# A change to a kernel

A Trainium2 kernel in raw Bass. Each change is traced through the code before it is run; then its result is given, and at the end why.

## The inputs

From the reference program:

~~~python
kernel_name = 'mk_gnn_resnorm_d2_gnn_r64_d0ba09'
~~~

The reference program's inputs, by name, type and shape:

~~~text
x: float32 [100000, 64]
src: int32 [25000]
dst: int32 [25000]
edge_type_32: int32 [25000]
L0_gnn_Wl0: float32 [128, 64]
L0_gnn_Wr0: float32 [128, 64]
L0_gnn_b0: float32 [128]
L0_gnn_Wl1: float32 [128, 128]
L0_gnn_Wr1: float32 [128, 128]
L0_gnn_b1: float32 [128]
L0_gnn_Wl2: float32 [64, 128]
L0_gnn_Wr2: float32 [64, 128]
L0_gnn_b2: float32 [64]
L0_gnn_g0: float32 [128]
L0_gnn_be0: float32 [128]
L0_gnn_g1: float32 [128]
L0_gnn_be1: float32 [128]
L1_gnn_basis: float32 [30, 64, 64]
L1_gnn_coeff: float32 [32, 30]
L1_gnn_self_weight: float32 [64, 64]
L1_gnn_bias: float32 [64]
~~~

## The kernel

This version passes the check below. Parts that the changes do not touch are left out, as marked.

~~~python
from contextlib import ExitStack
import concourse.bass as bass
import concourse.mybir as mybir
ALU = mybir.AluOpType
ACT = mybir.ActivationFunctionType
AX = mybir.AxisListType
F32 = mybir.dt.float32
I32 = mybir.dt.int32
P = 128
N_NODES = 100000
N_EDGES = 25000
IN = 64
HID = 128
OUT = 64
N_REL = 32
# ... lines 16 to 18 left out
E_GROUPS = -(-N_EDGES // GROUP)
E_TILES = E_GROUPS * J
E_ROWS = E_TILES * P
ZERO_ROW = E_ROWS
HALF = E_TILES // 2
# ... lines 24 to 28 left out
PAD_DST = 1 << 23
# ... lines 30 to 32 left out
def at(ap, g):
# ... lines 34 to 38 left out
    return ap[bass.ds(g, 1)].rearrange(f"z {spaced} -> (z {names[0]}) {rest}")
def cols(ap, start, n):
    return ap[:, bass.ds(start, n)] if not isinstance(start, int) else ap[:, start:start + n]
def later(slot, turn, k, ring):
    return (slot + k) % ring, turn + (slot + k) // ring
def loop(eng, n, unroll, body):
    turns = n // unroll
    if turns > 1:
        with eng.Fori(0, turns) as turn:
            for slot in range(unroll):
                body(turn * unroll + slot, slot, turn)
        first = turns * unroll
    else:
        first = 0
    for g in range(first, n):
        body(g, g % unroll, g // unroll)
def tools(nc, ctx, block):
    sems = []
    def clear():
        nc.clear_and_free_semaphores(sems)
        nc.all_engine_barrier()
    ctx.callback(clear)
    def sb(name, shape, dt=F32):
        return ctx.enter_context(nc.sbuf_tensor(f"{block}_{name}", shape, dt))
    def psum(name, banks=1):
        return ctx.enter_context(nc.psum_tensor(f"{block}_{name}", [P, 512] if banks == 1 else [P, banks, 512], F32))
    def sem(name):
        sems.append(nc.alloc_semaphore(f"{block}_{name}"))
        return sems[-1]
    def ring(name, n=2):
        return [sem(f"{name}{i}") for i in range(n)]
    return sb, psum, sem, ring
# ... lines 71 to 73 left out
        turn = k + first // unroll
        for slot in range(unroll):
# ... lines 76 to 78 left out
class Steps:
    def __init__(self, eng, sem, base=0):
        self.eng, self.sem, self.base, self.n = eng, sem, base, 0
    def did(self, instruction):
        instruction.then_inc(self.sem, 1)
        self.n += 1
        return self.base + self.n
    def settle(self):
        self.eng.wait_ge(self.sem, self.base + self.n)
class RunSums:
    def __init__(self, makers, dst_rows, dst_col, prev_last, width):
        sb, psum, sem, ring = makers
        self.dst_rows, self.dst_col, self.prev_last, self.width = dst_rows, dst_col, prev_last, width
        self.dst_tile = sb("run_dst_tile", [P, 2, GROUP], I32)
# ... lines 93 to 95 left out
        self.sums = psum("run_sums", 2)
# ... lines 97 to 101 left out
    def load(self, eng, g, slot):
        row = self.dst_rows[g:g + 1] if isinstance(g, int) else self.dst_rows[bass.ds(g, 1)]
        eng.dma_start(self.dst_tile[:, slot, :], row.rearrange("a c -> (a c)").partition_broadcast(P))\
# ... lines 105 to 107 left out
    def select(self, eng, g, slot, turn):
        eng.wait_ge(self.loaded[slot], 16 * turn + 16)
        tile = self.dst_tile[:, slot, :].rearrange("p (j c) -> p j c", j=J)
        for to, col in ((self.S, self.dst_col), (self.Q, self.prev_last)):
            eng.tensor_tensor(to[:, slot], tile, cols(col, g * J, J).unsqueeze(2).to_broadcast([P, J, P]),
                              ALU.is_equal).then_inc(self.selected, 1)
# ... lines 114 to 126 left out
    def scale(self, eng, g, j, to, weight_col):
        eng.wait_ge(self.copied, g * J + j + 2)
        eng.activation(to, self.kept[:, j % 2, 0:to.shape[-1]], ACT.Copy,
                       scale=cols(weight_col, g * J + j, 1)).then_inc(self.scaled, 1)
def gnn_program(nc, x, src, dst, edge_type_32, Wl0, Wr0, b0, Wl1, Wr1, b1, Wl2, Wr2, b2,
                g0, be0, g1, be1, basis, coeff, self_weight, bias, out):
# ... lines 133 to 139 stand in the diff
    agg1 = scratch("agg1", [E_ROWS + 1, HID])
    agg2 = scratch("agg2", [E_ROWS + 1, OUT])
    h0_src = scratch("h0_src", [E_GROUPS, P, GROUP])
    h0_dst = scratch("h0_dst", [E_GROUPS, P, GROUP])
    h1_dst = scratch("h1_dst", [E_GROUPS, P, GROUP])
    u_src = scratch("u_src", [E_GROUPS, P, J * OUT])
    u_dst = scratch("u_dst", [E_GROUPS, P, J * OUT])
    x1_by_rel = scratch("x1_by_rel", [R_TILES * P, OUT])
    msg_by_rel = scratch("msg_by_rel", [R_TILES * P, OUT])
    rel_weights = scratch("rel_weights", [N_REL, IN, OUT])
    def grouped(a, width):
        return a[0:E_ROWS].rearrange("(g p j) f -> g p (j f)", p=P, j=J)
    slot_home = scratch("slot_home", [P, E_TILES], I32)
    rel_home = scratch("rel_home", [P, E_TILES], I32)
# ... lines 154 to 161 stand in the diff
        ident = keep("ident", [P, P])
        ones = keep("ones", [P, P])
        src_col = keep("src_col", [P, E_TILES])
        dst_col = keep("dst_col", [P, E_TILES])
        typ_col = keep("typ_col", [P, E_TILES])
# ... lines 167 to 169 left out
        slot_idx = keep("slot_idx", [P, E_TILES], I32)
        rel_pos = keep("rel_pos", [P, E_TILES], I32)
        out_idx = keep("out_idx", [P, E_TILES], I32)
# ... lines 173 to 191 left out
        with ExitStack() as ctx:
            sb, psum, sem, ring = makers = tools(nc, ctx, "layout")
            rows_i = sb("rows_i", [HALF, 4, 2, P], I32)
            rows_f = sb("rows_f", [HALF, 4, 2, P])
# ... lines 196 to 200 left out
            basis_sb = sb("basis_sb", [N_BASES, IN * OUT])
            rw_sb = sb("rw_sb", [N_REL, IN * OUT])
            zeros = sb("zeros", [P, 2048])
            rsel = sb("rsel", [P, 4])
            idT = sb("idT", [IN, P])
# ... lines 206 to 218 stand in the diff
                eng.iota(rsel[:, 0:1].bitcast(I32), [[0, 1]], base=0, channel_multiplier=1).then_inc(s_pool, 1)
                eng.wait_ge(s_pool, 2)
                eng.affine_select(out=ident[:], in_=ident[:], compare_op=ALU.not_equal, fill=1.0,
# ... lines 222 to 234 stand in the diff
                             (w2raw[:, 0, :], Wl2), (w2raw[:, 1, :], Wr2), (ws_sb[:], self_weight),
                             (coeff_sb[:], coeff), (basis_sb[:], basis.rearrange("b i o -> b (i o)")),
                             (Ws2[0:IN, 0:OUT], self_weight), (Ws2[IN:P, OUT:], self_weight),
                             (b2_pair[0:IN], b2.rearrange("(p a) -> p a", a=1)),
                             (b2_pair[IN:P], b2.rearrange("(p a) -> p a", a=1)),
                             (b2_row[:], b2.partition_broadcast(P)), (bias_row[:], bias.partition_broadcast(P)),
                             (G0, g0.rearrange("(p a) -> p a", a=1)), (BE0, be0.rearrange("(p a) -> p a", a=1)),
# ... lines 242 to 255 stand in the diff
                width, n = flat.shape[1], 0
                for c in range(0, width, 2048):
                    w = min(2048, width - c)
                    eng.dma_start(flat[:, c:c + w], zeros[:, 0:w]).then_inc(s_zeroed, 16)
# ... lines 260 to 265 left out
            def _(eng):
                t = Steps(eng, s_pe)
                eng.wait_ge(s_const, 1)
                eng.wait_ge(s_weights, 16 * 23)
                for n in range(4):
                    t.did(eng.transpose(p[0][:, n * P:(n + 1) * P], wraw[:, n, :], ident[:]))
                t.did(eng.transpose(p[1][:, 0:P], wraw[:, 4, :], ident[:]))
# ... lines 273 to 279 stand in the diff
                                            ident[0:HALF, 0:HALF]))
                eng.wait_ge(s_dve, 8)
                for c in range(8):
                    if c >= 2:
                        eng.wait_ge(s_rw, c - 1)
                    t.did(eng.matmul(p[6 + c % 2][0:N_REL, :], coeffT[:], basis_sb[:, c * 512:(c + 1) * 512],
                                     start=True, stop=True))
                eng.wait_ge(s_dve, 13)
                t.did(eng.matmul(p[0][:, 0:OUT], idT[:], ws_sb[:], start=True, stop=True))
                t.did(eng.transpose(p[1][0:OUT, 0:P], U_h[:, 0:OUT], ident[:]))
                eng.wait_ge(s_dve, 14)
# ... lines 291 to 306 stand in the diff
                    t.did(eng.tensor_copy(w[:], p[0][:, n * P:(n + 1) * P]))
                t.did(eng.tensor_copy(Wl1T[:], p[1][:, 0:P]))
                t.did(eng.tensor_copy(W2_msg[:], p[1][:, P:2 * P]))
                t.did(eng.tensor_copy(coeffT[:], p[1][0:N_BASES, 256:256 + N_REL]))
                t.did(eng.tensor_reduce(mean_c[:, 0:1], p[1][:, P + OUT:2 * P], AX.X, ALU.add))
                t.settle()
                t.did(eng.tensor_scalar(mean_c[:, 0:1], mean_c[:, 0:1], -1.0 / OUT, None, ALU.mult))
# ... lines 314 to 321 left out
                for h in range(2):
                    q = slice(h * IN, (h + 1) * IN)
# ... lines 324 to 327 left out
                for h in range(2):
                    q = slice(h * IN, (h + 1) * IN)
# ... lines 330 to 332 left out
                t.did(eng.tensor_reduce(mean_c[:, 1:2], U_h[:, OUT:], AX.X, ALU.add))
                for h in range(2):
                    q = slice(h * IN, (h + 1) * IN)
                    t.did(eng.tensor_reduce(mean_c[q, 2:3], U_x[q, h * P + OUT:(h + 1) * P], AX.X, ALU.add))
                t.did(eng.tensor_reduce(mean_c[:, 3:4], bias_row[:], AX.X, ALU.add))
                t.settle()
                t.did(eng.tensor_scalar(mean_c[:], mean_c[:], -1.0 / OUT, None, ALU.mult))
                t.settle()
                t.did(eng.tensor_scalar(U_h[:, OUT:], U_h[:, OUT:], mean_c[:, 1:2], None, ALU.add))
                for h in range(2):
                    q = slice(h * IN, (h + 1) * IN)
# ... lines 344 to 350 left out
                t.did(eng.tensor_copy(rsel[:, 1:2], rsel[:, 0:1].bitcast(I32)))
                t.settle()
                t.did(eng.tensor_tensor(last_col[:], dst_col[:], p[5][:, 0:E_TILES], ALU.not_equal))
                t.did(eng.tensor_scalar(prev_last[:], dst_col[:], float(N_NODES), None, ALU.is_lt))
                t.did(eng.tensor_scalar(is_127[:], rsel[:, 1:2], float(P - 1), None, ALU.is_equal))
                t.settle()
                t.did(eng.tensor_tensor(last_col[:], last_col[:], prev_last[:], ALU.mult))
                t.settle()
                t.did(eng.memset(prev_last[:, 0:1], -1.0))
                t.did(eng.tensor_scalar(prev_last[:, 1:], dst_col[:, 0:E_TILES - 1], 1.0, is_127[:],
                                        ALU.add, ALU.mult))
                t.settle()
                t.did(eng.tensor_scalar(prev_last[:, 1:], prev_last[:, 1:], -1.0, None, ALU.add))
                t.did(eng.tensor_scalar(weight_col[:], dst_col[:], -float(PAD_DST), None, ALU.add))
                t.settle()
                t.did(eng.tensor_tensor(weight_col[:], weight_col[:], last_col[:], ALU.mult))
                t.settle()
                t.did(eng.tensor_scalar(out_idx[:], weight_col[:], float(PAD_DST), None, ALU.add))
                t.settle()
            @block.scalar
            def _(eng):
                for c in range(8):
                    eng.wait_ge(s_pe, 17 + c)
                    eng.activation(rw_sb[:, c * 512:(c + 1) * 512], p[6 + c % 2][0:N_REL, :], ACT.Copy).then_inc(s_rw, 1)
        RING = 4
        DRING = 8
        with ExitStack() as ctx:
            sb, psum, sem, ring = makers = tools(nc, ctx, "lookup")
            xd = sb("xd", [P, DRING, J * IN])
            xg = sb("xg", [P, RING, J * IN])
            tab = sb("tab", [P, RING, J, P], I32)
            idx = sb("idx", [P, 3, RING, J], I32)
# ... lines 383 to 385 left out
            tile_i = sb("tile_i", [P, 2, E_TILES], I32)
# ... lines 387 to 389 left out
            junk = sb("junk", [P, J, E_TILES])
            number = sb("number", [P, P])
            match = sb("match", [P, 2, J, P])
            before = sb("before", [P, P])
            sel_row = sb("sel_row", [P, P])
            ramp = sb("ramp", [P, R_TILES], I32)
# ... lines 396 to 398 left out
            count = sb("count", [P, N_REL, E_TILES])
            upto = sb("upto", [P, N_REL, E_TILES])
            rel = sb("rel", [P, 8, N_REL])
            rel_i = sb("rel_i", [P, N_REL], I32)
            part_id = sb("part_id", [P, 2], I32)
# ... lines 404 to 406 left out
            weight_row = sb("weight_row", [P, R_TILES // 2], I32)
            xsum = sb("xsum", [P, IN])
            zero = sb("zero", [P, 256])
            pGram = psum("pGram")
            pSum = psum("pSum")
            pFirst = psum("pFirst")
            pRel = psum("pRel", 4)
# ... lines 414 to 423 left out
            s_count, s_hit = sem("s_count"), sem("s_hit")
            s_slots, s_homes = sem("s_slots"), sem("s_homes")
            block = ctx.enter_context(nc.Block())
            x_dense = x[0:D_GROUPS * GROUP].rearrange("(g p q) f -> g p (q f)", p=P, q=J)
            x_tail = x[D_GROUPS * GROUP:N_NODES].rearrange("(p q) f -> p (q f)", q=J)
            hot_flat, within_flat, count_flat = (a[:].rearrange("p r t -> p (r t)") for a in (hot, within, count))
# ... lines 430 to 432 left out
            def _(eng):
                def load(g, slot, turn):
                    eng.wait_ge(d_free, g + 1)
                    eng.dma_start(xd[:, slot, :], at(x_dense, g)).then_inc(d_loaded[slot], 16)
                loop(eng, D_GROUPS, DRING, load)
                eng.wait_ge(d_free, D_GROUPS + 1)
                slot = D_GROUPS % DRING
                eng.dma_start(xd[0:TAIL_P, slot, :], x_tail).then_inc(d_loaded[slot], 16)
                eng.dma_start(out_home, out_idx[:]).then_inc(s_homes, 16)
                eng.wait_ge(s_slots, 1)
                eng.dma_start(rel_home, rel_pos[:]).then_inc(s_homes, 16)
                eng.dma_start(weight_home, weight_row[:]).then_inc(s_homes, 16)
                eng.dma_start(slot_home, slot_idx[:]).then_inc(s_homes, 16)
                eng.wait_ge(s_homes, 64)
            @block.gpsimd
            def _(eng):
                eng.iota(ramp[:], [[1, R_TILES]], base=0, channel_multiplier=0).then_inc(s_const, 1)
                eng.memset(before[:], 0.0).then_inc(s_const, 1)
                for h in range(2):
                    eng.iota(part_id[:, h:h + 1], [[0, 1]], base=-IN * h, channel_multiplier=1).then_inc(s_const, 1)
                eng.wait_ge(s_const, 4)
                eng.affine_select(out=before[:], in_=before[:], compare_op=ALU.is_ge, fill=1.0,
                                  base=0, pattern=[[-1, P]], channel_multiplier=1).then_inc(s_const, 1)
                for w in range(2):
                    def gather_x(g, slot, turn, w=w):
                        eng.wait_ge(idx_ready[w], g + 1)
                        eng.sem_inc(s_begun, 1)
                        for j in range(J):
                            eng.indirect_dma_start(
                                xg[:, slot, j * IN:(j + 1) * IN], None, x,
                                bass.IndirectOffsetOnAxis(ap=idx[:, w, slot, j:j + 1], axis=0)).then_inc(got[w][slot], 16)
                    loop(eng, E_GROUPS, RING, gather_x)
                def gather_dst(g, slot, turn):
                    eng.wait_ge(idx_ready[2], g + 1)
                    eng.sem_inc(s_begun, 1)
                    for j in range(J):
                        eng.indirect_dma_start(
                            tab[:, slot, j, :], None, dst_table,
                            bass.IndirectOffsetOnAxis(ap=idx[:, 2, slot, j:j + 1], axis=0)).then_inc(got[2][slot], 16)
                loop(eng, E_GROUPS, RING, gather_dst)
            @block.scalar
            def _(eng):
                for slot in range(RING):
                    eng.sem_inc(kept[0][slot], 16)
                for w, column, home in ((0, src_col, x_src), (1, dst_in, x_dst)):
# ... lines 478 to 483 left out
                    def stage(g, slot, w=w, column=column):
                        eng.activation(idx[:, w, slot, :], cols(column, g * J, J), ACT.Copy).then_inc(idx_ready[w], 1)
# ... lines 486 to 495 left out
                    loop(eng, E_GROUPS - 2, RING, both)
# ... lines 497 to 499 left out
                def stage_tile(g, slot, turn):
                    eng.wait_ge(s_matched, g + 1)
                    eng.activation(idx[:, 2, slot, :], cols(tile_of, g * J, J), ACT.Copy).then_inc(idx_ready[2], 1)
                loop(eng, E_GROUPS, RING, stage_tile)
# ... lines 504 to 506 left out
            def _(eng):
                eng.wait_ge(s_dve, 3)
                eng.matmul(pFirst[:, 0:E_TILES], sel_row[:], dst_col[:], start=True, stop=True).then_inc(s_first, 1)
                eng.matmul(pGram[0:IN, 0:IN], zero[:, 0:IN], zero[:, 0:IN], start=True, stop=False)
                eng.matmul(pSum[:, 0:J * IN], zero[:, 0:P], zero[:], start=True, stop=False)
                eng.sem_inc(d_free, DRING)
                def add(g, slot, turn, p=P, last=False):
                    eng.wait_ge(d_loaded[slot], 16 * turn + 16)
                    for q in range(J):
                        rows = xd[0:p, slot, q * IN:(q + 1) * IN]
                        eng.matmul(pGram[0:IN, 0:IN], rows, rows, start=False, stop=last and q == J - 1)
                    eng.matmul(pSum[:, 0:J * IN], ones[0:p, :], xd[0:p, slot, :], start=False,
                               stop=last).then_inc(d_free, 1)
                loop(eng, D_GROUPS, DRING, add)
                add(D_GROUPS, D_GROUPS % DRING, D_GROUPS // DRING, TAIL_P, True)
                eng.wait_ge(s_hot, 1)
                eng.wait_ge(s_const, 5)
                for n, (c, w) in enumerate(CHUNKS):
                    if n >= 2:
                        eng.wait_ge(s_rel_got, 2 * (n - 1))
                    eng.matmul(pRel[:, n % 2, 0:w], before[:], hot_flat[:, c:c + w], start=True, stop=True).then_inc(s_rel, 1)
                    eng.matmul(pRel[:, 2 + n % 2, 0:w], ones[:], hot_flat[:, c:c + w], start=True, stop=True).then_inc(s_rel, 1)
            @block.vector
            def _(eng):
# ... lines 531 to 534 left out
                t.did(eng.tensor_scalar(sel_row[:], sel_row[:], ident[:, 0:1], None, ALU.mult))
# ... lines 536 to 543 left out
                def below(g, slot, turn):
                    for j in range(J):
                        eng.wait_ge(s_count, g * J + j + 1)
                        eng.tensor_scalar(junk[:, j, :], tile_first[:], cols(src_col, g * J + j, 1), 0.0,
                                          ALU.is_le, ALU.add, accum_out=cols(tile_of, g * J + j, 1)).then_inc(s_count, 1)
                eng.sem_inc(s_count, J)
                loop(eng, E_GROUPS, 1, below)
                eng.wait_ge(s_count, J + E_TILES)
# ... lines 552 to 555 left out
                relid = ramp_f[:, 0:N_REL].unsqueeze(2).to_broadcast([P, N_REL, E_TILES])
                eng.tensor_tensor(hot[:], typ_col[:].unsqueeze(1).to_broadcast([P, N_REL, E_TILES]), relid,
                                  ALU.is_equal).then_inc(s_hot, 1)
                for n, (c, w) in enumerate(CHUNKS):
# ... lines 560 to 565 left out
                t.did(eng.tensor_tensor_scan(upto_flat, ones[:, 0:1].to_broadcast([P, WIDTH]), count_flat, 0.0,
                                             ALU.mult, ALU.add))
# ... lines 568 to 583 left out
                t.did(eng.tensor_tensor_scan(pends, ones[:, 0:N_REL], size, 0.0, ALU.mult, ALU.add))
# ... lines 585 to 588 left out
                t.did(eng.tensor_tensor(upto[:], upto[:], count[:], ALU.subtract))
# ... lines 590 to 592 left out
                t.did(eng.tensor_tensor(within[:], within[:], shift.unsqueeze(2).to_broadcast([P, N_REL, E_TILES]), ALU.add))
                t.settle()
                t.did(eng.tensor_tensor(within[:], within[:], hot[:], ALU.mult))
                t.settle()
                t.did(eng.tensor_reduce(hit[:], within[:].rearrange("p r t -> p t r"), AX.X, ALU.add))
                t.settle()
                t.did(eng.tensor_copy(rel_pos[:], hit[:]))
                t.did(eng.tensor_scalar(ramp_f[:], ramp_f[:], float(P), None, ALU.mult))
                t.settle()
                for h in range(2):
                    part = slice(h * R_TILES // 2, (h + 1) * R_TILES // 2)
                    shape = [P, R_TILES // 2, N_REL]
                    t.did(eng.tensor_tensor(cmp[:], pends.unsqueeze(1).to_broadcast(shape),
                                            ramp_f[:, part].unsqueeze(2).to_broadcast(shape), ALU.is_le))
                    t.settle()
                    t.did(eng.tensor_reduce(rel_of[:, part], cmp[:], AX.X, ALU.add))
                    t.settle()
                t.did(eng.tensor_scalar(rel_of[:], rel_of[:], float(N_REL - 1), float(IN), ALU.min, ALU.mult))
                t.did(eng.tensor_copy(rel_start[:], part_id[:]))
                t.settle()
                for h in range(2):
                    q = slice(h * IN, (h + 1) * IN)
# ... lines 615 to 617 left out
                def search(g, slot, turn):
                    eng.wait_ge(got[2][slot], 16 * J * turn + 16 * J)
                    for j in range(J):
                        ins = eng.scalar_tensor_tensor(match[:, slot % 2, j, :], tab[:, slot, j, :],
                                                       cols(src_col, g * J + j, 1), number[:], ALU.is_equal, ALU.mult)
                    ins.then_inc(s_matched, 1)
                    eng.wait_ge(s_matched, g + 1 + RING)
                    eng.tensor_reduce(cols(hit, g * J, J), match[:, slot % 2, :, :], AX.X, ALU.max).then_inc(s_hit, 1)
                eng.wait_ge(s_dve, before_search)
                loop(eng, E_GROUPS, RING, search)
# ... lines 628 to 631 left out
                t.did(eng.tensor_scalar(less[:], hit[:], 0.0, None, ALU.is_gt))
                t.settle()
                t.did(eng.tensor_copy(tile_f[:], tile_i[:]))
                t.did(eng.tensor_scalar(hit[:], hit[:], -1.0, float(J), ALU.add, ALU.mult))
# ... lines 636 to 642 left out
                t.did(eng.tensor_tensor(hit[:], hit[:], less[:], ALU.mult))
# ... lines 644 to 647 left out
                t.did(eng.tensor_reduce(xsum[:], pSum[:, 0:J * IN].rearrange("p (q f) -> p f q", q=J), AX.X, ALU.add))
                t.settle()
                t.did(eng.tensor_tensor(xsum[0:IN], xsum[0:IN], ident[0:IN, 0:IN], ALU.mult))
                t.settle()
                t.did(eng.tensor_reduce(zsum[0:IN], xsum[0:IN], AX.X, ALU.add))
                t.settle()
        dst_rows = dst_flat[0:E_ROWS].rearrange("(g c) -> g c", c=GROUP)
        with ExitStack() as ctx:
            sb, psum, sem, ring = makers = tools(nc, ctx, "agg0")
            runs = RunSums(makers, dst_rows, dst_col, prev_last, IN + 1)
            xs = sb("xs", [P, 2, J, IN + 1])
            Z = sb("Z", [P, 2, J, P + 1])
# ... lines 660 to 662 left out
            pZ = psum("pZ")
            pBN = psum("pBN")
# ... lines 665 to 669 left out
            block = ctx.enter_context(nc.Block())
            @block.sync
            def _(eng):
                def load(g, slot):
                    runs.load(eng, g, slot)
                    eng.dma_start(xs[:, slot, :, 0:IN], at(x_src, g).rearrange("p (j f) -> p j f", j=J))\
                        .then_inc(z_loaded[slot], 16)
                    eng.dma_start(Z[:, slot, :, 0:IN], at(x_dst, g).rearrange("p (j f) -> p j f", j=J))\
                        .then_inc(z_loaded[slot], 16)
                def store(g, slot):
                    eng.wait_ge(runs.scaled, J * g + J + 2)
                    eng.dma_start(at(agg0_g, g).rearrange("p (j f) -> p j f", j=J), Z[:, slot, :, IN:P])\
                        .then_inc(z_stored[slot], 16)
                def both(g, slot, turn):
                    store(g, slot)
                    eng.wait_ge(s_gram, g + 1)
                    load(g + 2, slot)
                load(0, 0)
                load(1, 1)
                loop(eng, E_GROUPS - 2, 2, both)
                for g in range(E_GROUPS - 2, E_GROUPS):
                    store(g, g % 2)
                for slot in range(2):
                    eng.wait_ge(z_stored[slot], 16 * len(range(slot, E_GROUPS, 2)) + 16)
            @block.tensor
            def _(eng):
                eng.wait_ge(s_ones, 3)
                eng.matmul(pZ[:, 0:P + 1], wy[:, 0:P], wy[:], start=True, stop=False)
                def group(g, slot, turn, last=False):
                    def gram_of(j):
                        eng.wait_ge(runs.scaled, g * J + j + 3)
                        rows = Z[:, slot, j, :]
                        return eng.matmul(pZ[:, 0:P + 1], rows[:, 0:P], rows, start=False, stop=last and j == J - 1)
# ... lines 703 to 708 left out
                loop(eng, E_GROUPS - 1, 2, group)
# ... lines 710 to 718 left out
            def _(eng):
                for slot in range(2):
                    eng.sem_inc(z_stored[slot], 16)
                eng.sem_inc(runs.scaled, 2)
                def group(g, slot, turn):
                    eng.wait_ge(z_stored[slot], 16 * turn + 16)
                    for j in range(J):
                        eng.wait_ge(s_weighed, g * J + j + 1)
                        runs.scale(eng, g, j, Z[:, slot, j, IN:P], weight_col)
                loop(eng, E_GROUPS, 2, group)
                eng.wait_ge(s_var, 1)
                eng.activation(st[:, 4:5], st[:, 2:3], ACT.Sqrt).then_inc(s_std, 1)
            @block.vector
            def _(eng):
# ... lines 733 to 736 left out
                def group(g, slot, turn):
                    runs.select(eng, g, slot, turn)
                    for j in range(J):
# ... lines 740 to 742 left out
                        eng.tensor_tensor(cols(weight_col, g * J + j, 1), cols(last_col, g * J + j, 1),
                                          recip[:, j:j + 1], ALU.mult).then_inc(s_weighed, 1)
                loop(eng, E_GROUPS, 2, group)
# ... lines 746 to 753 left out
                t.did(eng.tensor_tensor(wy[:, 0:HID], W0[:], pBN[:, 0:HID], ALU.mult))
# ... lines 755 to 757 left out
                t.did(eng.tensor_scalar(mean, pBN[:, HID:HID + 1], 1.0 / N_NODES, None, ALU.mult))
                t.did(eng.tensor_scalar(ex2, pBN[:, HID + 2:HID + 3], 1.0 / N_NODES, None, ALU.mult))
                t.settle()
                t.did(eng.tensor_tensor(var, mean, mean, ALU.mult))
# ... lines 762 to 768 left out
                t.did(eng.tensor_tensor(SC0, G0, var, ALU.mult))
# ... lines 770 to 773 left out
                t.did(eng.tensor_tensor(tmp, tmp, SC0, ALU.mult))
# ... lines 775 to 777 left out
                t.did(eng.tensor_tensor(tmp, SC0, pBN[:, HID + 1:HID + 2], ALU.mult))
# ... lines 779 to 782 left out
        with ExitStack() as ctx:
            sb, psum, sem, ring = makers = tools(nc, ctx, "layer1")
            runs = RunSums(makers, dst_rows, dst_col, prev_last, HID)
# ... lines 786 to 788 left out
            Z = sb("Z", [P, 2, J, P])
            idx = sb("idx", [P, 2, J], I32)
# ... lines 791 to 794 left out
            pXT, pH0, pH1, pZT, pHE, pM = (psum(n) for n in ("pXT", "pH0", "pH1", "pZT", "pHE", "pM"))
            d_loaded = ring("d_loaded", DRING)
# ... lines 797 to 809 left out
            def _(eng):
                def load_rows(h, slot):
                    eng.dma_start(idx[:, slot, :], cols(slot_home, h * J, J)).then_inc(i_loaded[slot], 16)
# ... lines 813 to 851 left out
            def _(eng):
                def gather(h, slot, turn):
                    eng.wait_ge(i_loaded[slot], 16 * turn + 16)
                    eng.sem_inc(s_begun, 1)
                    for j in range(J):
                        eng.indirect_dma_start(Z[:, slot, j, IN:P], None, agg0,
                                               bass.IndirectOffsetOnAxis(ap=idx[:, slot, j:j + 1], axis=0))\
                            .then_inc(gathered[slot], 16)
                loop(eng, E_GROUPS, 2, gather)
# ... lines 861 to 961 left out
            def _(eng):
# ... lines 963 to 970 left out
                def stats_dense(d):
                    w = 4 * rows_of(d)
                    eng.wait_ge(d_h1, d + 1)
                    eng.bn_stats(cols(statD, d * 6, 6), pH1[:, 0:w]).then_inc(d_stats, 1)
# ... lines 975 to 995 left out
        with ExitStack() as ctx:
            sb, psum, sem, ring = makers = tools(nc, ctx, "bn1")
            Z = sb("Z", [P, 2, J, P])
# ... lines 999 to 1016 left out
            def _(eng):
                def load(h, slot):
                    for to, of in ((Z[:, slot, :, 0:IN], x_dst), (Z[:, slot, :, IN:P], agg0_g), (A[:, slot], agg1_g)):
                        eng.dma_start(to, at(of, h).rearrange("p (j f) -> p j f", j=J)).then_inc(loaded[slot], 16)
# ... lines 1021 to 1079 left out
            def _(eng):
                for s in (c_z, c_a, c_h0, c_v0):
                    eng.sem_inc(s, 1)
                for slot in range(2):
                    eng.sem_inc(h0_stored[slot], 16)
                def group(g, slot, turn):
                    eng.wait_ge(s_Z, g + 1)
                    eng.activation(zT[:], pZ[:], ACT.Copy).then_inc(c_z, 1)
                    eng.wait_ge(s_A, g + 1)
                    eng.activation(aT[:, slot, :], pA[:], ACT.Copy).then_inc(c_a, 1)
                    eng.wait_ge(s_H0, g + 1)
                    eng.wait_ge(h0_stored[slot], 16 * turn + 16)
                    eng.activation(h0[:, slot, :], pH0[:], ACT.Relu, bias=SH0, scale=SC0).then_inc(c_h0, 1)
                    eng.wait_ge(s_V0, g + 1)
                    eng.activation(h0v[:, slot, :], pV0[:], ACT.Relu, bias=SH0, scale=SC0).then_inc(c_v0, 1)
                loop(eng, E_GROUPS, 2, group)
                eng.wait_ge(s_var, 1)
                eng.activation(st[:, 11:12], st[:, 10:11], ACT.Sqrt).then_inc(s_std, 1)
            @block.vector
            def _(eng):
# ... lines 1100 to 1103 left out
                def group(g, slot, turn):
# ... lines 1105 to 1107 left out
                    eng.bn_stats(cols(statT, g * 6, 6), pH1[:]).then_inc(c_h1, 1)
                    eng.wait_ge(s_V1, g + 1)
                    eng.bn_stats(cols(statV, g * 6, 6), pV1[:]).then_inc(c_v1, 1)
# ... lines 1111 to 1151 left out
        with ExitStack() as ctx:
            sb, psum, sem, ring = makers = tools(nc, ctx, "layer2")
# ... lines 1154 to 1179 left out
            def _(eng):
# ... lines 1181 to 1183 left out
                def load_idx(h, slot):
                    eng.dma_start(idx[:, slot, :], cols(slot_home, h * J, J)).then_inc(i_loaded[slot], 16)
# ... lines 1186 to 1226 left out
            def _(eng):
                def gather(h, slot, turn):
                    eng.wait_ge(i_loaded[slot], 16 * turn + 16)
                    eng.sem_inc(s_begun, 1)
                    for j in range(J):
                        eng.indirect_dma_start(A[:, slot, j, :], None, agg1,
                                               bass.IndirectOffsetOnAxis(ap=idx[:, slot, j:j + 1], axis=0))\
                            .then_inc(gathered[slot], 16)
                loop(eng, E_GROUPS, 2, gather)
# ... lines 1236 to 1362 left out
        with ExitStack() as ctx:
            sb, psum, sem, ring = makers = tools(nc, ctx, "dense")
# ... lines 1365 to 1376 left out
            d_T, d_X, d_H0, d_R0, d_H1, d_R1, d_h2, d_U = (
                sem(f"d_{n}") for n in ("T", "X", "H0", "R0", "H1", "R1", "h2", "U"))
# ... lines 1379 to 1396 left out
            def _(eng):
                def load_e(h, slot):
                    eng.dma_start(idx[:, slot, 0, :], cols(slot_home, h * J, J)).then_inc(e_idx[slot], 16)
                    eng.dma_start(idx[:, slot, 1, :], cols(rel_home, h * J, J)).then_inc(e_idx[slot], 16)
# ... lines 1401 to 1427 left out
            def _(eng):
# ... lines 1429 to 1435 left out
                def scatter(h, slot):
                    eng.wait_ge(e_x1, h + 1)
                    eng.sem_inc(s_begun, 1)
                    for j in range(J):
                        eng.indirect_dma_start(x1_by_rel, bass.IndirectOffsetOnAxis(ap=idx[:, slot, 1, j:j + 1], axis=0),
                                               x1[:, slot, j, :], None).then_inc(scattered[slot], 16)
# ... lines 1442 to 1552 left out
            def _(eng):
# ... lines 1554 to 1565 left out
                def variance(d, slot, squared, sq, mean, var, s_mean, s_var):
                    p = rows_of(d)
                    eng.wait_ge(squared, d + 1)
                    eng.tensor_reduce(mean[0:p, slot % 2], sq[0:p, slot % 2], AX.X, ALU.add).then_inc(s_mean, 1)
                    eng.wait_ge(s_mean, d + 1)
                    eng.tensor_scalar(var[0:p, slot % 2], mean[0:p, slot % 2], 1.0 / OUT, LN_EPS, ALU.mult, ALU.add).then_inc(s_var, 1)
                def first_norm(d, slot):
# ... lines 1573 to 1577 left out
                    eng.tensor_tensor(y[0:p, slot % 2], um, r1[0:p, slot % 2].unsqueeze(2).to_broadcast([p, J, OUT]),
                                      ALU.mult).then_inc(d_y, 1)
                    eng.wait_ge(d_y, d + 3)
                    eng.tensor_tensor(y[0:p, slot % 2], y[0:p, slot % 2],
                                      biasC_row[0:p].unsqueeze(1).to_broadcast([p, J, OUT]), ALU.add).then_inc(d_yb, 1)
                def second_norm(d, slot, turn):
# ... lines 1584 to 1588 left out
                    eng.tensor_tensor(o[0:p, slot % 4], y[0:p, slot % 2],
                                      r2[0:p, slot % 2].unsqueeze(2).to_broadcast([p, J, OUT]), ALU.mult).then_inc(d_out, 1)
                def rows(g, slot, turn, part):
# ... lines 1592 to 1642 left out
        with ExitStack() as ctx:
            sb, psum, sem, ring = makers = tools(nc, ctx, "relations")
# ... lines 1645 to 1657 left out
            def _(eng):
                def load(m, slot):
                    eng.dma_start(idx[:, slot, :], cols(weight_home, m * 2, 2)).then_inc(i_loaded[slot], 16)
                    eng.dma_start(xr[:, slot], at(x_tiles, m)).then_inc(x_loaded[slot], 16)
                def group(m, slot, turn):
                    eng.wait_ge(s_M, m + 1)
                    if not isinstance(m, int) or m + 2 < R_GROUPS:
                        load(m + 2, slot)
                    eng.wait_ge(c_M, m + 3)
                    eng.dma_start(at(msg_tiles, m), msg[:, slot]).then_inc(m_stored[slot], 16)
                load(0, 0)
                load(1, 1)
                loop(eng, R_GROUPS - 2, 2, group)
                for m in range(R_GROUPS - 2, R_GROUPS):
                    group(m, m % 2, m // 2)
                for slot in range(2):
                    eng.wait_ge(m_stored[slot], 16 * len(range(slot, R_GROUPS, 2)) + 16)
            @block.gpsimd
            def _(eng):
                def gather(m, slot, turn):
                    eng.wait_ge(i_loaded[slot], 16 * turn + 16)
                    eng.sem_inc(s_begun, 1)
                    for h in range(2):
                        eng.indirect_dma_start(W[:, slot, h, :], None, weight_rows,
                                               bass.IndirectOffsetOnAxis(ap=idx[:, slot, h:h + 1], axis=0))\
                            .then_inc(w_got[slot], 16)
                loop(eng, R_GROUPS, 2, gather)
# ... lines 1685 to 1711 left out
            def _(eng):
                eng.sem_inc(c_T, 2)
                def copy(m, slot, turn):
                    eng.wait_ge(s_T, m + 1)
                    eng.wait_ge(c_M, m + 1)
                    eng.activation(xrT[:, slot, :], pT[:, slot, 0:2 * P], ACT.Copy).then_inc(c_T, 1)
                loop(eng, R_GROUPS, 2, copy)
            @block.vector
            def _(eng):
                eng.sem_inc(c_M, 2)
                for slot in range(2):
                    eng.sem_inc(m_stored[slot], 16)
                def copy(m, slot, turn):
                    eng.wait_ge(s_M, m + 1)
                    eng.wait_ge(m_stored[slot], 16 * turn + 16)
                    eng.tensor_copy(msg[:, slot].rearrange("p (h k) f -> p k h f", k=2),
                                    pM[:, 2 * slot:2 * slot + 2, 0:P].rearrange("p k (h f) -> p k h f", h=2))\
                        .then_inc(c_M, 1)
                loop(eng, R_GROUPS, 2, copy)
        RING = 4
        with ExitStack() as ctx:
            sb, psum, sem, ring = makers = tools(nc, ctx, "final")
# ... lines 1734 to 1756 left out
            def _(eng):
                def load(h, slot):
                    eng.dma_start(idx[:, slot, 0, :], cols(rel_home, h * J, J)).then_inc(i_loaded[slot], 16)
                    eng.dma_start(idx[:, slot, 1, :], cols(out_home, h * J, J)).then_inc(i_loaded[slot], 16)
# ... lines 1761 to 1780 left out
            def _(eng):
# ... lines 1782 to 1788 left out
                def scatter(h, slot):
                    eng.wait_ge(s_o, h + 1)
                    eng.sem_inc(s_begun, 1)
                    for j in range(J):
                        eng.indirect_dma_start(out, bass.IndirectOffsetOnAxis(ap=idx[:, slot, 1, j:j + 1], axis=0),
                                               o[:, slot, j, :], None, bounds_check=N_NODES - 1, oob_is_err=False)\
                            .then_inc(scattered[slot], 16)
# ... lines 1796 to 1807 left out
            def _(eng):
# ... lines 1809 to 1814 left out
                def own(h, slot):
# ... lines 1816 to 1960 left out
~~~

## The check

Each version is built for the chip and then run in the instruction-level simulator with its race detector on. The run must end, and the outputs must be finite and agree with the reference within bounds. A version can fail by a data race, a semaphore race, a deadlock, NaN or inf, wrong values, a read of memory that it has not written, or a refusal by the build. The simulator fills memory that was never written with NaN and refuses most reads of bytes that still belong to an earlier tile. The race detector takes semaphore waits and drains, with what follows from them, as order. Queue order serves between TensorE's matmuls and transposes, except in the row-tile case below; on another engine it does not order a compute instruction's write after an earlier compute instruction's read, whatever the distance. It also counts as data races, when nothing orders them, two engines on one PSUM bank and 32-partition quadrant, reads included; two matmuls from different row tiles of one tiling mode into one bank and quadrant; and two Pool instructions in which different Q7 cores both read or both write the same 16 partitions, the cores being counted from each operand's start partition. A wait on an engine's compute instruction covers its earlier compute instructions. Most reads of SBUF or PSUM bytes last written under another tensor's name are refused, padding included.

## Change 1, to the kernel above

~~~diff
--- before.py
+++ after.py
@@ -133,7 +133,10 @@
     persistent = ExitStack()
     def scratch(name, shape, dt=F32):
         return nc.dram_tensor(name, shape, dt).ap()
+    src_flat = scratch("src_flat", [E_ROWS], I32)
     dst_flat = scratch("dst_flat", [E_ROWS + P], I32)
+    typ_flat = scratch("typ_flat", [E_ROWS], I32)
+    edge_sorted = scratch("edge_sorted", [E_ROWS, 3], I32)
     x_src = scratch("x_src", [E_GROUPS, P, J * IN])
     x_dst = scratch("x_dst", [E_GROUPS, P, J * IN])
     agg0 = scratch("agg0", [E_ROWS + 1, IN])
@@ -154,8 +157,132 @@
     weight_home = scratch("weight_home", [P, R_TILES // 2], I32)
     out_home = scratch("out_home", [P, E_TILES], I32)
     agg0_g, agg1_g, agg2_g = grouped(agg0, IN), grouped(agg1, HID), grouped(agg2, OUT)
+    src_table = src_flat.rearrange("(t c) -> t c", c=P)
     dst_table = dst_flat[0:E_ROWS].rearrange("(t c) -> t c", c=P)
+    typ_table = typ_flat.rearrange("(t c) -> t c", c=P)
     dst_next = dst_flat[1:E_ROWS + 1].rearrange("(t c) -> t c", c=P)
+    with ExitStack() as ctx:
+        sb, psum, sem, ring = makers = tools(nc, ctx, "order")
+        rows_i = sb("rows_i", [HALF, 4, 2, P], I32)
+        falls = sb("falls", [HALF, 2, P])
+        n_falls = sb("n_falls", [HALF, 2])
+        any_fall = sb("any_fall", [1, 1], I32)
+        col_i = sb("col_i", [P, 3, E_TILES], I32)
+        dst_f = sb("dst_f", [P, E_TILES])
+        every = sb("every", [P, E_ROWS], I32)
+        SEG = E_ROWS // 8
+        junk = sb("junk", [P, SEG])
+        lower = sb("lower", [P, P])
+        tie = sb("tie", [P, P])
+        counts = sb("counts", [P, 9])
+        rank = sb("rank", [P, 1])
+        rank_i = sb("rank_i", [P, 2, 1], I32)
+        edge = sb("edge", [P, 2, 3], I32)
+        pF = psum("pF")
+        s_edges, s_loaded, s_out, s_next = sem("s_edges"), sem("s_loaded"), sem("s_out"), sem("s_next")
+        s_falls, s_summed, s_flag = sem("s_falls"), sem("s_summed"), sem("s_flag")
+        s_cols, s_lower, s_float, s_count = sem("s_cols"), sem("s_lower"), sem("s_float"), sem("s_count")
+        s_staged, s_gone, s_free, s_back = sem("s_staged"), ring("s_gone"), sem("s_free"), sem("s_back")
+        block = ctx.enter_context(nc.Block())
+        FULL = N_EDGES // P
+        REST = N_EDGES - FULL * P
+        tables = (src_table, dst_table, typ_table)
+        flats = (src_flat, dst_flat[0:E_ROWS], typ_flat)
+        @block.sync
+        def _(eng):
+            eng.wait_ge(s_edges, 2)
+            for n, a in enumerate((src, dst, edge_type_32)):
+                eng.dma_start(rows_i[:, n, 0, :], a[0:HALF * P].rearrange("(t c) -> t c", c=P)).then_inc(s_loaded, 16)
+                eng.dma_start(rows_i[0:FULL - HALF, n, 1, :],
+                              a[HALF * P:FULL * P].rearrange("(t c) -> t c", c=P)).then_inc(s_loaded, 16)
+                eng.dma_start(rows_i[FULL - HALF:FULL - HALF + 1, n, 1, 0:REST],
+                              a[FULL * P:N_EDGES].rearrange("(t c) -> t c", t=1)).then_inc(s_loaded, 16)
+            eng.wait_ge(s_loaded, 16 * 9)
+            for n in range(3):
+                for h in range(2):
+                    eng.dma_start(tables[n][h * HALF:(h + 1) * HALF], rows_i[:, n, h, :]).then_inc(s_out, 16)
+            eng.dma_start(dst_flat[E_ROWS:E_ROWS + P].rearrange("(t c) -> t c", t=1),
+                          rows_i[HALF - 1:HALF, 3, 0, :]).then_inc(s_out, 16)
+            eng.wait_ge(s_out, 16 * 7)
+            for h in range(2):
+                eng.dma_start(rows_i[:, 3, h, :], dst_next[h * HALF:(h + 1) * HALF]).then_inc(s_next, 16)
+            eng.wait_ge(s_flag, 1)
+            with eng.If(eng.value_load(any_fall[0:1, 0:1]) != 0):
+                for n in range(3):
+                    for c in range(0, E_TILES, 28):
+                        eng.dma_start(col_i[:, n, c:c + 28], flats[n][c * P:(c + 28) * P].rearrange("(t p) -> p t", p=P))\
+                            .then_inc(s_cols, 16)
+                eng.dma_start(every[:], flats[1].partition_broadcast(P)).then_inc(s_cols, 16)
+                eng.wait_ge(s_free, 2 + E_TILES)
+                for n in range(3):
+                    for c in range(0, E_TILES, 28):
+                        rows = slice(c * P, (c + 28) * P)
+                        eng.dma_start(flats[n][rows].rearrange("(e a) -> e a", a=1), edge_sorted[rows, n:n + 1])\
+                            .then_inc(s_back, 16)
+                eng.wait_ge(s_back, 16 * 3 * (E_TILES // 28))
+        @block.tensor
+        def _(eng):
+            eng.wait_ge(s_falls, 2)
+            eng.matmul(pF[0:1, 0:1], n_falls[:, 0:1], n_falls[:, 1:2], start=True, stop=True).then_inc(s_summed, 1)
+        @block.gpsimd
+        def _(eng):
+            eng.wait_ge(s_flag, 1)
+            with eng.If(eng.value_load(any_fall[0:1, 0:1]) != 0):
+                eng.memset(lower[:], 1.0).then_inc(s_lower, 1)
+                eng.wait_ge(s_lower, 1)
+                eng.affine_select(out=lower[:], in_=lower[:], compare_op=ALU.is_gt, fill=0.0,
+                                  base=0, pattern=[[-1, P]], channel_multiplier=1).then_inc(s_lower, 1)
+                def scatter(t, slot, turn):
+                    eng.wait_ge(s_staged, 2 * t + 2)
+                    eng.sem_inc(s_lower, 1)
+                    eng.indirect_dma_start(edge_sorted, bass.IndirectOffsetOnAxis(ap=rank_i[:, slot, :], axis=0),
+                                           edge[:, slot, :], None).then_inc(s_gone[slot], 16)
+                    eng.wait_ge(s_gone[slot], 16 * turn + 16)
+                    eng.sem_inc(s_free, 1)
+                loop(eng, E_TILES, 2, scatter)
+        @block.vector
+        def _(eng):
+            eng.memset(rows_i[:], 0).then_inc(s_edges, 1)
+            eng.wait_ge(s_edges, 1)
+            eng.memset(rows_i[:, 1:4:2, :, :], PAD_DST).then_inc(s_edges, 1)
+            eng.memset(n_falls[:, 1:2], 1.0).then_inc(s_falls, 1)
+            eng.wait_ge(s_loaded, 16 * 9)
+            eng.wait_ge(s_next, 32)
+            eng.tensor_tensor(falls[:], rows_i[:, 1], rows_i[:, 3], ALU.is_gt).then_inc(s_count, 1)
+            eng.wait_ge(s_count, 1)
+            eng.tensor_reduce(n_falls[:, 0:1], falls[:], AX.XY, ALU.add).then_inc(s_falls, 1)
+            eng.wait_ge(s_summed, 1)
+            eng.tensor_copy(any_fall[:], pF[0:1, 0:1]).then_inc(s_flag, 1)
+            eng.wait_ge(s_flag, 1)
+            with eng.If(eng.value_load(any_fall[0:1, 0:1]) != 0):
+                eng.wait_ge(s_cols, 16 * (3 * (E_TILES // 28) + 1))
+                eng.wait_ge(s_lower, 2)
+                eng.tensor_copy(dst_f[:], col_i[:, 1, :]).then_inc(s_float, 1)
+                every_f = every[:].bitcast(F32)
+                eng.tensor_copy(every_f, every[:]).then_inc(s_float, 1)
+                eng.wait_ge(s_float, 2)
+                eng.sem_inc(s_free, 2)
+                STEPS = 12
+                def count(t, slot, turn):
+                    own = cols(every_f, t * P, P)
+                    mine = cols(dst_f, t, 1)
+                    n = t * STEPS + 1
+                    for i in range(8):
+                        eng.tensor_scalar(junk[:], every_f[:, i * SEG:(i + 1) * SEG], mine, 0.0, ALU.is_lt, ALU.add,
+                                          accum_out=counts[:, i:i + 1]).then_inc(s_count, 1)
+                        eng.wait_ge(s_count, n + i + 1)
+                    eng.scalar_tensor_tensor(tie[:], own, mine, lower[:], ALU.is_equal, ALU.mult).then_inc(s_count, 1)
+                    eng.wait_ge(s_count, n + 9)
+                    eng.tensor_reduce(counts[:, 8:9], tie[:], AX.X, ALU.add).then_inc(s_count, 1)
+                    eng.tensor_scalar(own, own, -0.5, None, ALU.add).then_inc(s_count, 1)
+                    eng.wait_ge(s_count, n + 11)
+                    eng.tensor_reduce(rank[:], counts[:], AX.X, ALU.add).then_inc(s_count, 1)
+                    eng.wait_ge(s_count, n + 12)
+                    eng.wait_ge(s_free, t + 1)
+                    eng.tensor_copy(rank_i[:, slot, :], rank[:]).then_inc(s_staged, 1)
+                    eng.tensor_copy(edge[:, slot, :].unsqueeze(2), col_i[:, :, bass.ds(t, 1)]).then_inc(s_staged, 1)
+                    eng.wait_ge(s_staged, 2 * t + 2)
+                loop(eng, E_TILES, 2, count)
     def keep(name, shape, dt=F32):
         return persistent.enter_context(nc.sbuf_tensor(name, shape, dt))
     with persistent:
@@ -206,13 +333,11 @@
             r2cT = sb("r2cT", [OUT, P])
             mean_c = sb("mean_c", [P, 4])
             p = [psum(f"p{i}") for i in range(8)]
-            s_loaded, s_edges, s_weights = sem("s_loaded"), sem("s_edges"), sem("s_weights")
-            s_dst_out, s_next, s_next_set = sem("s_dst_out"), sem("s_next"), sem("s_next_set")
+            s_loaded, s_weights = sem("s_loaded"), sem("s_weights")
+            s_set = sem("s_set")
             s_const, s_zero, s_zeroed, s_pool = sem("s_const"), sem("s_zero"), sem("s_zeroed"), sem("s_pool")
             s_dve, s_pe, s_rw, s_rw_out = sem("s_dve"), sem("s_pe"), sem("s_rw"), sem("s_rw_out")
             block = ctx.enter_context(nc.Block())
-            FULL = N_EDGES // P
-            REST = N_EDGES - FULL * P
             @block.gpsimd
             def _(eng):
                 eng.memset(ident[:], 0.0).then_inc(s_pool, 1)
@@ -222,13 +347,9 @@
                                   base=0, pattern=[[-1, P]], channel_multiplier=1).then_inc(s_const, 1)
             @block.sync
             def _(eng):
-                eng.wait_ge(s_edges, 2)
-                for n, a in enumerate((src, dst, edge_type_32)):
-                    eng.dma_start(rows_i[:, n, 0, :], a[0:HALF * P].rearrange("(t c) -> t c", c=P)).then_inc(s_loaded, 16)
-                    eng.dma_start(rows_i[0:FULL - HALF, n, 1, :],
-                                  a[HALF * P:FULL * P].rearrange("(t c) -> t c", c=P)).then_inc(s_loaded, 16)
-                    eng.dma_start(rows_i[FULL - HALF:FULL - HALF + 1, n, 1, 0:REST],
-                                  a[FULL * P:N_EDGES].rearrange("(t c) -> t c", t=1)).then_inc(s_loaded, 16)
+                for n, table in enumerate((src_table, dst_table, typ_table, dst_next)):
+                    for h in range(2):
+                        eng.dma_start(rows_i[:, n, h, :], table[h * HALF:(h + 1) * HALF]).then_inc(s_loaded, 16)
                 eng.wait_ge(s_zero, 4)
                 for d, s in ((wraw[:, 0, 0:IN], Wr0), (wraw[:, 0, IN:], Wl0), (wraw[:, 1, 0:IN], Wr0),
                              (wraw[:, 2, IN:], Wr0), (wraw[:, 3, :], Wr1), (wraw[:, 4, :], Wl1),
@@ -242,14 +363,6 @@
                              (B0, b0.rearrange("(p a) -> p a", a=1)), (G1, g1.rearrange("(p a) -> p a", a=1)),
                              (BE1, be1.rearrange("(p a) -> p a", a=1)), (B1, b1.rearrange("(p a) -> p a", a=1))):
                     eng.dma_start(d, s).then_inc(s_weights, 16)
-                eng.wait_ge(s_loaded, 16 * 9)
-                eng.dma_start(dst_table[0:HALF], rows_i[:, 1, 0, :]).then_inc(s_dst_out, 16)
-                eng.dma_start(dst_table[HALF:E_TILES], rows_i[:, 1, 1, :]).then_inc(s_dst_out, 16)
-                eng.dma_start(dst_flat[E_ROWS:E_ROWS + P].rearrange("(t c) -> t c", t=1),
-                              rows_i[HALF - 1:HALF, 3, 0, :]).then_inc(s_dst_out, 16)
-                eng.wait_ge(s_dst_out, 48)
-                eng.dma_start(rows_i[:, 3, 0, :], dst_next[0:HALF]).then_inc(s_next, 16)
-                eng.dma_start(rows_i[:, 3, 1, :], dst_next[HALF:E_TILES]).then_inc(s_next, 16)
                 for a in (agg0, agg1, agg2):
                     eng.dma_start(a[E_ROWS:E_ROWS + 1], zeros[0:1, 0:a.shape[1]]).then_inc(s_zeroed, 16)
                 flat = x1_by_rel.rearrange("(p q) f -> p (q f)", p=P)
@@ -273,7 +386,7 @@
                 for n in range(2):
                     t.did(eng.transpose(p[1][:, P + n * OUT:P + (n + 1) * OUT], w2raw[:, n, :], ident[0:OUT, 0:OUT]))
                 t.did(eng.transpose(p[1][0:N_BASES, 256:256 + N_REL], coeff_sb[:], ident[0:N_REL, 0:N_REL]))
-                eng.wait_ge(s_next_set, 1)
+                eng.wait_ge(s_set, 1)
                 for n in range(4):
                     for h in range(2):
                         t.did(eng.transpose(p[2 + n][:, h * HALF:(h + 1) * HALF], rows_f[:, n, h, :],
@@ -291,16 +404,12 @@
                 t.did(eng.matmul(p[0][:, OUT:2 * OUT], r2cT[:], ws_sb[:], start=True, stop=True))
             @block.vector
             def _(eng):
-                eng.memset(rows_i[:], 0).then_inc(s_edges, 1)
-                eng.wait_ge(s_edges, 1)
-                eng.memset(rows_i[:, 1:4:2, :, :], PAD_DST).then_inc(s_edges, 1)
                 eng.memset(wraw[:], 0.0).then_inc(s_zero, 1)
                 eng.memset(Ws2[:], 0.0).then_inc(s_zero, 1)
                 eng.memset(zeros[:], 0.0).then_inc(s_zero, 1)
                 eng.memset(ones[:], 1.0).then_inc(s_zero, 1)
-                eng.wait_ge(s_loaded, 16 * 9)
-                eng.wait_ge(s_next, 32)
-                eng.tensor_copy(rows_f[:], rows_i[:]).then_inc(s_next_set, 1)
+                eng.wait_ge(s_loaded, 16 * 8)
+                eng.tensor_copy(rows_f[:], rows_i[:]).then_inc(s_set, 1)
                 t = Steps(eng, s_dve)
                 eng.wait_ge(s_pe, 8)
                 for n, w in enumerate((W0, W0_top, W0_bot, Wr1T)):
~~~

### Trace

1. Hunks in order.
- Scratch: adds DRAM `src_flat`, `typ_flat` [E_ROWS] and `edge_sorted` [E_ROWS, 3].
- New block "order": SBUF `rows_i`, `falls`, `every` and others, PSUM `pF`, about fourteen semaphores, and programs on sync, tensor, gpsimd and vector. Three engines have an `If` on `any_fall`.
- Layout semaphores: drops `s_edges`, `s_dst_out`, `s_next`, `s_next_set`; adds `s_set`. `FULL`/`REST` move up.
- Layout sync: eight loads from the four tables replace nine input loads, and the dst store and shifted reload go.
- Layout tensor: waits on `s_set`. Layout vector: two `rows_i` memsets go, and the wait becomes `16 * 8`.

2. Constants. `pSum[:, 0:J * IN]` against `zero` [P, 256] gives J = 4, and the `p (j c)` view gives GROUP = 512. E_GROUPS = 49, E_TILES = 196, E_ROWS = 25088, HALF = 98, FULL = 195, REST = 40, SEG = 3136. 196 / 28 = 7 exactly, so no column chunk is cut short.

3. Space. `every` is 100352 bytes, `junk` 12544, `rows_i` 4096, `col_i` 2352, `falls` 1024, `dst_f` 784, and `lower` plus `tie` 1024. The rest is tens of bytes plus padding. About 122 KB is well below 208 KiB, and the persistent tensors are allocated only afterwards.

4. Is every byte of `rows_i` set before it is stored? Memset 0 gives `s_edges` 1, the wait follows, then `rows_i[:, 1:4:2]` = PAD_DST gives 2. Sync waits for 2. Loads fill h=0 partitions 0..97, h=1 partitions 0..96, and partition 97 columns 0..39. Columns 40..127 keep 0 for src and type, PAD_DST for dst. Sync then waits for 144 = 9 DMAs. Complete.

5. Stores and shifted reload. Six table stores and one tail row from `rows_i[97, 3, 0]` put `s_out` at 112, and `16 * 7` matches. The tail read of plane 3 and the reload that overwrites plane 3 stand on either side of that wait. The reload also reads DRAM that those stores wrote. DMAs on one queue are not ordered by it, as the Trainium skill's DMA page says under "Two DMAs through the same engine are not ordered"; the full completion count is what orders them here. `dst_next` ends at element E_ROWS, which the tail row wrote.

6. Vector in "order". It waits for `s_loaded` 144 and `s_next` 32, so planes 1 and 3 are whole. Only DMA reads of plane 1 could still run beside it, and those do not conflict. `falls` is followed by `s_count` 1 and a wait before `tensor_reduce` over XY into `n_falls[:, 0:1]`. `s_falls` goes 1 (memset of column 1), then 2 (the reduce). Tensor waits for 2, which covers both vector writes.

7. Matmul. K = 98, output [1, 1] in `pF`, start=True, both operands in SBUF at partition 0. The sum counts falls. Vector waits for `s_summed` before reading PSUM, so the bank is not shared in time. The fp32 to int32 copy goes to SBUF and raises `s_flag`. Sync, gpsimd and vector each wait for 1 before `value_load`. No later write of `any_fall` exists.

8. Which way does the branch go? Values are at most 2^23, exact in fp32. The last real dst against PAD is a rise, and PAD against PAD is not greater. The version before compares each dst with its neighbour for `last_col` and searches a tile by `tile_first` <= src, without any sorting. That works only on ascending dst, and it passes on the drawn inputs. The flag should therefore be 0 and all three bodies skipped together. No engine waits outside an `If` on `s_cols`, `s_lower`, `s_free`, `s_staged`, `s_gone` or `s_back`, so skipping cannot hang anything.

9. The bodies must still build, and should hold if entered. `s_cols` needs 21 column DMAs plus 1 = 22, and the wait is `16 * (3 * 7 + 1)`. Each column DMA has 128 x 28 = 3584 four-byte runs, inefficient but under 65,535 per engine. `every` rows are 100352 bytes, but 25088 elements have many divisors. The write-back has 3584 elements per DMA, 21 DMAs, waited to 336.

10. `count` per tile: 8 + 1 + 1 + 1 + 1 = 12 increments, STEPS = 12. For t = 0, n = 1: the eight accumulations reach 9, tie 10 (wait n+9), tie reduce and the -0.5 update 12 (n+11), rank reduce 13 (n+12). For t = 100, n = 1201 and the end is 1213. For t = 195, n = 2341 and the end is 2353. The update of `own` comes after the tie read has been waited for. The next tile starts after waits that cover it.

11. Ranks. Earlier tiles stand 0.5 lower, so equal dst there counts as less. Within the tile `lower[p, c]` keeps p > c. Ranks are unique and stable, so the scatter repeats no row.

12. Slot reuse. `wait_ge(s_free, t + 1)` with base 2 means t-1 scatters finished, through t-2, the previous owner of slot t % 2. Gpsimd waits for `s_staged` 2t+2 and then its own `s_gone` 16*turn+16. Turns: 196 / 2 = 98, no tail. Sync waits for 198 before reading `edge_sorted`, and the flats' readers ended before vector first raised `s_free`.

13. Legality. `scalar_tensor_tensor` and accumulating `tensor_scalar` take the same forms as in `search` and `below`. `[P, 3, 1]` copies match in shape. Gpsimd has no PSUM operand. `own` and `lower` start at partition 0. The form `value_load(...) != 0` under `eng.If` is new here, and its builder behaviour is not printed.

14. Leaving the block. Outstanding DMAs: `s_loaded` and `s_out` are waited for by sync, `s_next` by vector. Is each semaphore quiet when `clear()` runs? Each raised one has had its final value waited for: `s_edges` 2, `s_falls` 2, `s_summed` 1, `s_flag` 1, `s_count` 1. The same helper ends with `all_engine_barrier()`, so the layout loads come after it.

15. Layout. The removed memsets' bytes are now all supplied: 4 planes x 2 halves x 98 partitions x 128 columns by eight DMAs into `layout_rows_i`. Vector waits for 128 = 8 x 16 before `tensor_copy(rows_f, rows_i)`, and `s_set` releases the transposes. The removed `s_dst_out` wait had guarded the dst store, which is now complete a block earlier. A use of a dropped name in the left-out lines cannot be excluded, though the diff shows none. The new inputs hold the same values as before, plane 3 included.

16. Weighing. No unordered access or uncovered read appears. The riskiest new access is the reload of plane 3 from `dst_flat`, closed by `eng.wait_ge(s_out, 16 * 7)`. The remaining doubt is how the builder takes the `If` bodies with their loops. The forecast is a pass.

Verdict before the run: it passes the check (chance of passing: 80 in 100).

### Result

The version was refused by the build.

~~~text
ValueError: Your last dimension for src_flat ap.ap=[[1, 128], [128, 28]] isn't contiguous! This results in O(n) DMAs for 1 element each. Fix or silence with `dma_start(..., allow_slow_non_contiguous=True)` or `with nc.allow_non_contiguous_dma(reason=...)`, which add [1, 1] padding
  line 2068, in kernel: gnn_program(nc, *args)
  line 191, in gnn_program: @block.sync
  line 213, in _: eng.dma_start(col_i[:, n, c:c + 28], flats[n][c * P:(c + 28) * P].rearrange("(t p) -> p t", p=P))\
~~~

## Trying a fix

The builder refuses the `col_i` load at line 213: the source view `"(t p) -> p t"` is `[[1, 128], [128, 28]]`, so its last dimension steps 128 elements and every 4-byte element is its own transfer. Change 1 added that line; step 9 counted its 3584 runs but judged them only inefficient. The write-back has the same slip: `edge_sorted[rows, n:n + 1]` steps 3 elements, hidden by a last dimension of one. This repair uses contiguous rows without silencing the check. With edge `p * 196 + t` at partition p, column t, each load is 128 rows of 196; `own` must then step 196. Ties go by (t, p), still unique ranks. For the write-back, whole `edge_sorted` rows land in the finished `every`, vector separates the three fields into `col_i`, and contiguous stores follow.

~~~diff
--- before.py
+++ after.py
@@ -210,15 +210,12 @@
             with eng.If(eng.value_load(any_fall[0:1, 0:1]) != 0):
                 for n in range(3):
-                    for c in range(0, E_TILES, 28):
-                        eng.dma_start(col_i[:, n, c:c + 28], flats[n][c * P:(c + 28) * P].rearrange("(t p) -> p t", p=P))\
-                            .then_inc(s_cols, 16)
+                    eng.dma_start(col_i[:, n, :], flats[n].rearrange("(p t) -> p t", t=E_TILES)).then_inc(s_cols, 16)
                 eng.dma_start(every[:], flats[1].partition_broadcast(P)).then_inc(s_cols, 16)
                 eng.wait_ge(s_free, 2 + E_TILES)
+                eng.dma_start(every[:, 0:3 * E_TILES], edge_sorted.rearrange("(p t) n -> p (t n)", t=E_TILES)).then_inc(s_back, 16)
+                eng.wait_ge(s_float, 3)
                 for n in range(3):
-                    for c in range(0, E_TILES, 28):
-                        rows = slice(c * P, (c + 28) * P)
-                        eng.dma_start(flats[n][rows].rearrange("(e a) -> e a", a=1), edge_sorted[rows, n:n + 1])\
-                            .then_inc(s_back, 16)
-                eng.wait_ge(s_back, 16 * 3 * (E_TILES // 28))
+                    eng.dma_start(flats[n].rearrange("(p t) -> p t", t=E_TILES), col_i[:, n, :]).then_inc(s_back, 16)
+                eng.wait_ge(s_back, 16 * 4)
         @block.tensor
         def _(eng):
@@ -256,14 +253,15 @@
             eng.wait_ge(s_flag, 1)
             with eng.If(eng.value_load(any_fall[0:1, 0:1]) != 0):
-                eng.wait_ge(s_cols, 16 * (3 * (E_TILES // 28) + 1))
+                eng.wait_ge(s_cols, 16 * 4)
                 eng.wait_ge(s_lower, 2)
                 eng.tensor_copy(dst_f[:], col_i[:, 1, :]).then_inc(s_float, 1)
                 every_f = every[:].bitcast(F32)
                 eng.tensor_copy(every_f, every[:]).then_inc(s_float, 1)
+                every_t = every_f.rearrange("q (p t) -> q p t", t=E_TILES)
                 eng.wait_ge(s_float, 2)
                 eng.sem_inc(s_free, 2)
                 STEPS = 12
                 def count(t, slot, turn):
-                    own = cols(every_f, t * P, P)
+                    own = every_t[:, :, bass.ds(t, 1)]
                     mine = cols(dst_f, t, 1)
                     n = t * STEPS + 1
@@ -272,5 +270,6 @@
                                           accum_out=counts[:, i:i + 1]).then_inc(s_count, 1)
                         eng.wait_ge(s_count, n + i + 1)
-                    eng.scalar_tensor_tensor(tie[:], own, mine, lower[:], ALU.is_equal, ALU.mult).then_inc(s_count, 1)
+                    eng.scalar_tensor_tensor(tie[:].unsqueeze(2), own, mine, lower[:].unsqueeze(2),
+                                             ALU.is_equal, ALU.mult).then_inc(s_count, 1)
                     eng.wait_ge(s_count, n + 9)
                     eng.tensor_reduce(counts[:, 8:9], tie[:], AX.X, ALU.add).then_inc(s_count, 1)
@@ -284,4 +283,7 @@
                     eng.wait_ge(s_staged, 2 * t + 2)
                 loop(eng, E_TILES, 2, count)
+                eng.wait_ge(s_back, 16)
+                eng.tensor_copy(col_i[:].rearrange("p n t -> p t n"),
+                                every[:, 0:3 * E_TILES].rearrange("p (t n) -> p t n", n=3)).then_inc(s_float, 1)
     def keep(name, shape, dt=F32):
         return persistent.enter_context(nc.sbuf_tensor(name, shape, dt))
~~~

Every plain DMA of the branch now has contiguous last dimensions. Counts agree: `s_cols` 64, `s_back` 16 then 64, `s_float` 2 then 3. `every` is reloaded only after `s_free` 198, behind vector's last waited use, and no space is added. On ascending input the branch is skipped, so values should hold. What weighs against is the builder: it now reaches `value_load`, the loops inside `If` and the strided three-dimensional views, none yet proven here. Chance of passing: 66 in 100.

The patched version passed the check.

The run confirms that the repaired build is accepted and the check passes; the patched version was not run on a chip. The patch cures the fault: the loads themselves are contiguous, with no allowance. The message names only the `col_i` load; whether the build would also have refused the old write-back, whose last dimension is one element, was not tried. The try was wrong that the builder only now reaches `value_load`: the refused line 213 stands inside the `If`, so sync's `value_load` had already returned without an error. It gives up the stable order of step 11, since edges of equal dst now rank by (t, p). Whether the inputs entered the branch is not printed, so its counts, ranks and the reworked write-back are built but not proven by values.

## Why change 1 failed

The rule comes from the message: in raw Bass, as here, a `dma_start` whose last dimension is not contiguous is refused unless the kernel allows it explicitly. The Trainium skill, on DMA bandwidth and descriptors, gives the cost behind it: a strided last dimension lowers to one descriptor per element.

The enclosing `eng.If` does not help, because its body is built whatever value `any_fall` will have at run time. Before the change no such load was needed: the edge tables came in as contiguous rows of P, and TensorE transposed `rows_f` into columns.

On a chip. The build refuses this version, so no program exists and nothing reaches a chip.

The trace in hindsight. Step 9 went wrong. It looked at the very DMA that the message names and called its runs "inefficient but under 65,535 per engine". It tested the pattern only against the descriptor limit and took for granted that an inefficient pattern builds.

Step 13, on legality, covered the vector operands, the Pool operands and the `If`, but no DMA access pattern. Step 16 then placed the remaining doubt in the `If` bodies with their loops, not in the transfers inside them; the patched version builds with both. Step 6 also erred, harmlessly: no DMA read of plane 1 could still run beside the compare, since sync issued the reload only after `s_out` 112 and vector waited for `s_next` 32.

The printed line shows the fault: t stands last in `"(t p) -> p t"`, and no allowance stands on the line or around it. Step 8's inference that the branch is skipped may be right, but it gives the build no protection.

To carry over. When a change adds a DMA over a sliced or rearranged DRAM view, write out its [step, count] pairs and look for a last dimension whose step is not 1. If there is one, look for the explicit allowance too, even inside an `If` body that the inputs may never enter.
